# A change to a kernel

A Trainium2 kernel in Tile for eight cores. Each change is traced through the code before it is run; then its result is given, and at the end why.

## The reference

~~~python
import numpy as np
import jax
import jax.numpy as jnp
def _softmax(x, axis=-1):
    return jax.nn.softmax(x, axis=axis)
def _gelu(x):
    return jax.nn.gelu(x, approximate=True)
def _silu(x):
    return jax.nn.silu(x)
def _sigmoid(x):
    return jax.nn.sigmoid(x)
def _layernorm(x, axis=-1, eps=1e-05):
    m = jnp.mean(x, axis=axis, keepdims=True)
    v = jnp.var(x, axis=axis, keepdims=True)
    return (x - m) / jnp.sqrt(v + eps)
def _scatter_add(tgt, idx, src, axis=0):
    return tgt.at[idx].add(src)
def _segment_sum(src, seg, n):
    return jax.ops.segment_sum(src, seg, n)
kernel_name = 'mk_xattn_ffn_d1_seqx_r4_37f202'
def setup_float32(seed: int=0):
    np.random.seed(seed)
    _w = jnp.asarray
    def _rec_inputs():
        import jax
        import jax.numpy as jnp
        _rk = jax.random.key(0)
        x = -0.0003929 + 0.9999 * jax.random.normal(jax.random.fold_in(_rk, 1), (8, 112, 256), jnp.float32)
        _lenS = 112 - jax.random.randint(jax.random.fold_in(_rk, 7), (8,), 0, max(1, 112 // 4) + 1, jnp.int32)
        _lenS2 = 375 - jax.random.randint(jax.random.fold_in(_rk, 8), (8,), 0, max(1, 375 // 4) + 1, jnp.int32)
        _ctx_1024P = jax.random.normal(jax.random.fold_in(_rk, 11), (8, 16, 256), jnp.float32)
        _ctx_1024c = jax.random.dirichlet(jax.random.fold_in(_rk, 511), 0.3 * jnp.ones((16,), jnp.float32), (8, 375))
        _ctx_1024t = jnp.einsum('bsk,bkd->bsd', _ctx_1024c, _ctx_1024P)
        _ctx_1024t = _ctx_1024t * jax.lax.rsqrt(jnp.mean(jnp.square(_ctx_1024t)) + 1e-12) * 0.953939
        ctx_1024 = 4.13588e-05 + 0.999923 * (_ctx_1024t + 0.3 * jax.random.normal(jax.random.fold_in(_rk, 611), (8, 375, 256), jnp.float32))
        return (x, ctx_1024)
    x, ctx_1024 = _rec_inputs()
    def _L0_xattn_setup():
        import jax, jax.numpy as jnp
        import numpy as np
        key = jax.random.key(0)
        k1, k2 = jax.random.split(key)
        B, L, V, D = (8, 512, 256, 256)
        hidden_states = jax.random.normal(k1, (B, L, D), dtype=jnp.float32)
        visual_hidden_state = jax.random.normal(k2, (B, V, D), dtype=jnp.float32)
        return {'hidden_states': hidden_states, 'visual_hidden_state': visual_hidden_state}
    _L0_xattn_all = _L0_xattn_setup()
    _L0_xattn_in = {k: v for k, v in _L0_xattn_all.items() if k in ()}
    del _L0_xattn_all
    def _L0_ffn_setup():
        import jax, jax.numpy as jnp
        import numpy as np
        NUM_EXPERTS = 8
        N_EMBD = 256
        D_FF = 4 * N_EMBD
        B, S = (4, 512)
        key = jax.random.key(0)
        ks = jax.random.split(key, 6)
        x = jax.random.normal(ks[0], (B, S, N_EMBD), dtype=jnp.float32)
        gate_w = jax.random.normal(ks[1], (N_EMBD, NUM_EXPERTS), dtype=jnp.float32) * 0.02
        w1 = jax.random.normal(ks[2], (NUM_EXPERTS, N_EMBD, D_FF), dtype=jnp.float32) * 0.02
        b1 = jnp.zeros((NUM_EXPERTS, D_FF), dtype=jnp.float32)
        w2 = jax.random.normal(ks[3], (NUM_EXPERTS, D_FF, N_EMBD), dtype=jnp.float32) * 0.02
        b2 = jnp.zeros((NUM_EXPERTS, N_EMBD), dtype=jnp.float32)
        return {'x': x, 'gate_w': gate_w, 'w1': w1, 'b1': b1, 'w2': w2, 'b2': b2}
    _L0_ffn_all = _L0_ffn_setup()
    _L0_ffn_in = {k: v for k, v in _L0_ffn_all.items() if k in ('gate_w', 'w1', 'b1', 'w2', 'b2')}
    del _L0_ffn_all
    return {'x': x, 'ctx_1024': ctx_1024, 'L0_ffn_gate_w': _L0_ffn_in['gate_w'], 'L0_ffn_w1': _L0_ffn_in['w1'], 'L0_ffn_b1': _L0_ffn_in['b1'], 'L0_ffn_w2': _L0_ffn_in['w2'], 'L0_ffn_b2': _L0_ffn_in['b2']}
def reference_float32(x, ctx_1024, L0_ffn_gate_w, L0_ffn_w1, L0_ffn_b1, L0_ffn_w2, L0_ffn_b2):
    import jax
    import jax.numpy as jnp
    def _L0_xattn_ref(hidden_states, visual_hidden_state):
        import jax, jax.numpy as jnp
        import numpy as np
        scores = jnp.einsum('bld,bvd->blv', hidden_states, visual_hidden_state)
        probs = jax.nn.softmax(scores, axis=-1)
        return jnp.einsum('blv,bvd->bld', probs, visual_hidden_state)
    def _L0_ffn_ref(x, gate_w, w1, b1, w2, b2):
        import jax, jax.numpy as jnp
        import numpy as np
        NUM_EXPERTS = 8
        N_EMBD = 256
        D_FF = 4 * N_EMBD
        B, S = (4, 512)
        Bb, Ss, D = x.shape
        x_flat = x.reshape(-1, D)
        router_logits = x_flat @ gate_w
        router_probs = jax.nn.softmax(router_logits, axis=-1)
        expert_idx = jnp.argmax(router_probs, axis=-1)
        expert_w = jnp.take_along_axis(router_probs, expert_idx[:, None], axis=1)[:, 0]
        out = jnp.zeros_like(x_flat)
        for e in range(NUM_EXPERTS):
            h = jax.nn.gelu(x_flat @ w1[e] + b1[e], approximate=False)
            y = h @ w2[e] + b2[e]
            sel = expert_idx == e
            out = out + jnp.where(sel, expert_w, 0.0)[:, None] * y
        return out.reshape(Bb, Ss, D)
    x = x + _L0_xattn_ref(_layernorm(x, axis=-1), ctx_1024)
    x = x + _L0_ffn_ref(_layernorm(x, axis=-1), L0_ffn_gate_w, L0_ffn_w1, L0_ffn_b1, L0_ffn_w2, L0_ffn_b2)
    return x
_drawn_inputs = setup_float32
def setup_float32(seed=0):
    import zlib
    import numpy as np
    out = dict(_drawn_inputs(seed))
    spreads = {'L0_ffn_b1': (0.0, 0.8), 'L0_ffn_b2': (0.0, 0.678)}
    factors = {'L0_ffn_gate_w': 3.27, 'L0_ffn_w1': 4.435, 'L0_ffn_w2': 4.143}
    for name, (base, spread) in spreads.items():
        noise = np.random.default_rng([zlib.crc32(name.encode()), seed]).standard_normal(out[name].shape)
        drawn = base * np.exp(spread * noise) if base else spread * noise
        out[name] = jnp.asarray(drawn.astype(out[name].dtype))
    for name, factor in factors.items():
        out[name] = (out[name] * factor).astype(out[name].dtype)
    return out
def setup_inputs():
    return {k: jnp.asarray(v).astype(jnp.bfloat16) for k, v in setup_float32(0).items()}
def reference(**inputs):
    out = reference_float32(**{k: v.astype(jnp.float32) for k, v in inputs.items()})
    return jax.tree.map(lambda v: v.astype(jnp.bfloat16), out)
~~~

## The kernel

This version passes the check below.

~~~python
from concourse import mybir
from concourse.replica_groups import CoreAddress, get_dma_mask_from_physical, logical_to_physical_core_id
F32 = mybir.dt.float32
F16 = mybir.dt.float16
BF = mybir.dt.bfloat16
U32 = mybir.dt.uint32
I32 = mybir.dt.int32
ACTF = mybir.ActivationFunctionType
OP = mybir.AluOpType
AX = mybir.AxisListType
T, D, V, E, FF = 112, 256, 375, 8, 1024
NB, JB = 2, 16
NP = NB - 1
EX = 2 * JB + 2 + E
H = D // 2
VP, VJ = 125, 3
G = E + 1
EPS = 1e-5
US = 64.0
NARM = 512
ALL8 = ("core_a", "core_b", "hbm")
def input_shard_spec():
    return {
        "x": (ALL8, None, None),
        "ctx_1024": (ALL8, None, None),
        "L0_ffn_w1": (ALL8, None, None),
        "L0_ffn_b1": (ALL8, None),
        "L0_ffn_w2": (ALL8, None, None),
    }
def peer_masks(chip, node):
    phys = [logical_to_physical_core_id(8 * chip + r, node) for r in range(8)]
    return [get_dma_mask_from_physical(phys[r], phys[0]) for r in range(1, 8)]
def kernel(tc, ins, outs):
    nc = tc.nc
    x_in, ctx_in = ins["x"], ins["ctx_1024"]
    gw_in = ins["L0_ffn_gate_w"]
    w1_in, b1_in, w2_in, b2_in = (ins["L0_ffn_" + n] for n in ("w1", "b1", "w2", "b2"))
    out = outs[0]
    pe, dve, act, pool = nc.tensor, nc.vector, nc.scalar, nc.gpsimd
    with (
        tc.sbuf_pool(name="sb", bufs=1) as sb,
        tc.psum_pool(name="ps", bufs=1) as ps,
    ):
        recvb = sb.tile([128, E, EX], BF, name="recvb")
        recvp = sb.tile([128, NP, D], BF, name="recvp")
        yr = sb.tile([128, D], BF, name="yr")
        yl = [sb.tile([128, NP, H], BF, name=f"yl{h}") for h in range(2)]
        near = sb.tile([T, 3, D], BF, name="near")
        far = [sb.tile([T, 2, D], BF, name=f"far{i}") for i in range(2)]
        shared = [t[:] for t in (recvb, recvp, yr, *yl)] + [near[:], *(t[:] for t in far)]
        def bank(n, shape, dt, name):
            return ps.tile(shape, dt, name=name, tag=f"b{n}")
        def dummies(*widths):
            d_ps = bank(4, [128, 512], F32, "d_ps")
            for cols in widths:
                pe.matmul(d_ps[:, :cols], lhsT=zeros[:, :128], rhs=zeros[:, :cols], start=True, stop=True)
        with (
            tc.collective(replica_groups=[list(range(8))], shared_outs=shared, sems=8) as cc,
            tc.manual_schedule(),
        ):
            zeros = sb.tile([128, 512], BF, name="zeros")
            dve.memset(zeros[:], 0.0)
            x_sb = sb.tile([T, D], BF, name="x_sb")
            nc.sync.dma_start(out=x_sb[:], in_=x_in[0])
            ctx = sb.tile([VP, VJ, D], BF, name="ctx")
            nc.scalar.dma_start(out=ctx[:], in_=ctx_in[0].rearrange("(p j) d -> p j d", j=VJ))
            gw = sb.tile([128, 2, E], BF, name="gw")
            nc.sync.dma_start(out=gw[:], in_=gw_in[:, :].rearrange("(k p) e -> p k e", p=128))
            b1r = sb.tile([128, 128], BF, name="b1r")
            dve.memset(b1r[:], 0.0)
            nc.sync.dma_start(out=b1r[:8, :], in_=b1_in[0].rearrange("(c p) -> c p", p=128))
            b2a = sb.tile([128, D], BF, name="b2a")
            dve.memset(b2a[:], 1.0)
            nc.sync.dma_start(out=b2a[:E, :], in_=b2_in[:, :])
            w1 = sb.tile([128, 2, FF], BF, name="w1")
            for k in range(2):
                for h in range(2):
                    fs = slice(h * FF // 2, (h + 1) * FF // 2)
                    nc.sync.dma_start(out=w1[:, k, fs], in_=w1_in[0, k * 128:(k + 1) * 128, fs])
            w2 = sb.tile([128, 8, D], BF, name="w2")
            for lo, hi in ((0, 2), (2, 5), (5, 8)):
                nc.sync.dma_start(out=w2[:, lo:hi, :],
                                  in_=w2_in[0, lo * 128:hi * 128, :].rearrange("(c p) d -> p c d", p=128))
            act.preload_act_table_set("natural_log_exp_and_others")
            avg = sb.tile([128, 128], BF, name="avg")
            dve.memset(avg[:], 1.0 / D)
            ident = sb.tile([128, 128], BF, name="ident")
            pool.memset(ident[:], 1.0)
            pool.affine_select(out=ident[:], in_=ident[:], compare_op=OP.is_equal, fill=0.0,
                               base=0, pattern=[[-1, 128]], channel_multiplier=1)
            mhalf = sb.tile([T, 1], F32, name="mhalf")
            dve.memset(mhalf[:], -0.5)
            mone = sb.tile([T, 1], F32, name="mone")
            dve.memset(mone[:], -1.0)
            ones_h = sb.tile([1, 128], F16, name="ones_h")
            dve.memset(ones_h[:], 1.0)
            ones_t = sb.tile([T, 128], F16, name="ones_t")
            dve.memset(ones_t[:], 1.0)
            gg = sb.tile([128, 2, 2, G], F16, name="gg")
            dve.memset(gg[:, :, 0, E:G], 1.0 / (D * US))
            dve.memset(gg[:, :, 1, E:G], 0.0)
            identh = sb.tile([128, 128], F16, name="identh")
            dve.tensor_copy(out=identh[:], in_=ident[:])
            utri = sb.tile([T, T], F16, name="utri")
            pool.memset(utri[:], 1.0)
            pool.affine_select(out=utri[:], in_=utri[:], compare_op=OP.is_ge, fill=0.0,
                               base=0, pattern=[[1, T]], channel_multiplier=-1)
            iota_e = sb.tile([T, E], U32, name="iota_e")
            pool.iota(iota_e[:], pattern=[[1, E]], base=0, channel_multiplier=0)
            base_e = sb.tile([1, E], F16, name="base_e")
            pool.iota(base_e[:], pattern=[[128, E]], base=0, channel_multiplier=0,
                      allow_small_or_imprecise_dtypes=True)
            dummies(512, 512, 512, 512, 512, 128, 128, 128)
            st1 = sb.tile([T, 6], F32, name="st1")
            dve.bn_stats(out=st1[:], in_=x_sb[:])
            mv1 = sb.tile([T, 2], F32, name="mv1")
            dve.bn_aggr(out=mv1[:], in_=st1[:])
            xch = sb.tile([T, D], F16, name="xch")
            dve.tensor_scalar(out=xch[:], in0=x_sb[:], scalar1=mv1[:, 0:1], scalar2=None, op0=OP.subtract)
            xcl = sb.tile([T, D], F16, name="xcl")
            dve.scalar_tensor_tensor(out=xcl[:], in0=x_sb[:], scalar=mv1[:, 0:1], in1=xch[:],
                                     op0=OP.subtract, op1=OP.subtract)
            rs1 = sb.tile([T, 1], F32, name="rs1")
            pool.tensor_scalar(out=rs1[:], in0=mv1[:, 1:2], scalar1=EPS, scalar2=None, op0=OP.add)
            pool.tensor_tensor(out=rs1[:], in0=rs1[:], in1=mhalf[:], op=OP.pow)
            nrs1 = sb.tile([T, 1], F32, name="nrs1")
            pool.tensor_scalar(out=nrs1[:], in0=rs1[:], scalar1=-1.0, scalar2=None, op0=OP.mult)
            ohr = sb.tile([T, 128], F16, name="ohr")
            pool.memset(ohr[:], 0.0)
            pool.tensor_scalar(out=ohr[:, E:E + 1], in0=mv1[:, 0:1], scalar1=1.0, scalar2=None, op0=OP.mult)
            pool.tensor_tensor(out=ohr[:, E + 1:E + 2], in0=mv1[:, 0:1], in1=ohr[:, E:E + 1], op=OP.subtract)
            iota_s = sb.tile([T, NB, E, JB], F16, name="iota_s")
            pool.iota(iota_s[:], pattern=[[2 * JB, NB], [128, E], [1, JB]], base=1, channel_multiplier=0,
                      allow_small_or_imprecise_dtypes=True)
            qid = sb.tile([128, NP, 128], F16, name="qid")
            pool.iota(qid[:], pattern=[[-JB, NP], [1, 128]], base=0, channel_multiplier=0,
                      allow_small_or_imprecise_dtypes=True)
            qidt = sb.tile([128, NP, E, JB], F16, name="qidt")
            pool.iota(qidt[:], pattern=[[-JB, NP], [0, E], [-1, JB]], base=0, channel_multiplier=1,
                      allow_small_or_imprecise_dtypes=True)
            offr = sb.tile([128, E + 1], F32, name="offr")
            pool.memset(offr[:], 0.0)
            ones_e = sb.tile([128, E], F32, name="ones_e")
            pool.memset(ones_e[:], 1.0)
            before = sb.tile([128, E], F32, name="before")
            pool.memset(before[:], 1.0)
            pool.affine_select(out=before[:], in_=before[:], compare_op=OP.is_ge, fill=0.0,
                               base=-JB, pattern=[[-JB, E]], channel_multiplier=1)
            srow = sb.tile([128, 1], F32, name="srow")
            pool.iota(srow[:], pattern=[[0, 1]], base=0, channel_multiplier=1, allow_small_or_imprecise_dtypes=True)
            ctxT = sb.tile([128, 2, VJ, VP], BF, name="ctxT")
            cps = [bank(k, [128, VJ, 128], BF, f"c_ps{k}") for k in range(2)]
            xh_ps, xl_ps = (bank(n, [128, 2, T], F16, f"xt_ps{n}") for n in (2, 3))
            for k in range(2):
                for j in range(VJ):
                    pe.transpose(cps[k][:, j, :VP], ctx[:, j, k * 128:(k + 1) * 128], ident[:VP, :VP])
                if k == 0:
                    for kk in range(2):
                        pe.transpose(xh_ps[:, kk, :], xch[:, kk * 128:(kk + 1) * 128], identh[:T, :T])
            gm_ps = bank(5, [128, E], F32, "gm_ps")
            for k in range(2):
                pe.matmul(gm_ps[:], lhsT=avg[:], rhs=gw[:, k, :], start=(k == 0), stop=(k == 1))
            for k in range(2):
                pe.transpose(xl_ps[:, k, :], xcl[:, k * 128:(k + 1) * 128], identh[:T, :T])
            xhT = sb.tile([128, 2, T], F16, name="xhT")
            act.copy(out=ctxT[:, 0, :, :], in_=cps[0][:, :, :VP])
            dve.tensor_copy(out=xhT[:], in_=xh_ps[:])
            dve.tensor_copy(out=ctxT[:, 1, :, :], in_=cps[1][:, :, :VP])
            xlT = sb.tile([128, 2, T], F16, name="xlT")
            act.copy(out=xlT[:], in_=xl_ps[:])
            s_ps = bank(6, [T, VJ, VP], F32, "s_ps")
            for n, (lhs, k) in enumerate(((xhT, 0), (xhT, 1), (xlT, 0), (xlT, 1))):
                for js in ([slice(0, 1), slice(1, 2), slice(2, 3)] if n == 2 else [slice(0, VJ)]):
                    pe.matmul(s_ps[:, js, :], lhsT=lhs[:, k, :], rhs=ctxT[:, k, js, :], start=(n == 0), stop=(n == 3))
            gc = sb.tile([128, 2, E], F32, name="gc")
            dve.tensor_tensor(out=gc[:], in0=gw[:], in1=gm_ps[:, None, :].broadcast_to([128, 2, E]), op=OP.subtract)
            dve.tensor_copy(out=gg[:, :, 0, :E], in_=gc[:])
            dve.tensor_tensor(out=gg[:, :, 1, :E], in0=gc[:], in1=gg[:, :, 0, :E], op=OP.subtract)
            cg_ps = bank(7, [VP, VJ, 2, G], F32, "cg_ps")
            for j in range(VJ):
                for k in range(2):
                    pe.matmul(cg_ps[:, j, :, :], lhsT=ctxT[:, k, j, :], rhs=gg[:, k, :, :], start=(k == 0), stop=(k == 1))
            xg_ps = bank(0, [T, 2, G], F32, "xg_ps")
            for k in range(2):
                pe.matmul(xg_ps[:], lhsT=xhT[:, k, :], rhs=gg[:, k, :, :], start=(k == 0), stop=False)
            for k in range(2):
                pe.matmul(xg_ps[:, 0, :], lhsT=xlT[:, k, :], rhs=gg[:, k, 0, :], start=False, stop=(k == 1))
            nmx = sb.tile([T, 1], F32, name="nmx")
            junk = sb.tile([T, VJ, VP], BF, name="junk")
            dve.tensor_scalar(out=junk[:], in0=s_ps[:], scalar1=nrs1[:], scalar2=3.0e38,
                              op0=OP.mult, op1=OP.min, accum_out=nmx[:])
            prob = sb.tile([T, VJ, VP], F16, name="prob")
            ssum = sb.tile([T, 1], F32, name="ssum")
            act.activation(out=prob[:], in_=s_ps[:], func=ACTF.Exp, bias=nmx[:], scale=rs1[:], accum_out=ssum[:])
            cg = sb.tile([VP, VJ, G], F32, name="cg")
            dve.tensor_reduce(out=cg[:], in_=cg_ps[:].rearrange("p j h g -> p j g h"), op=OP.add, axis=AX.X)
            cgs = sb.tile([VP, VJ, 2, G], F16, name="cgs")
            dve.tensor_copy(out=cgs[:, :, 0, :], in_=cg[:])
            dve.tensor_tensor(out=cgs[:, :, 1, :], in0=cg[:], in1=cgs[:, :, 0, :], op=OP.subtract)
            xl = sb.tile([T, G], F32, name="xl")
            dve.tensor_reduce(out=xl[:], in_=xg_ps[:].rearrange("p h g -> p g h"), op=OP.add, axis=AX.X)
            pT_ps = [bank(1, [VP, 2, T], F16, "pT_ps0"), bank(2, [VP, 1, T], F16, "pT_ps1")]
            for j in range(VJ):
                pe.transpose(pT_ps[j // 2][:, j % 2, :], prob[:, j, :], identh[:T, :T])
            dgh = sb.tile([T, T], F16, name="dgh")
            dve.tensor_scalar(out=dgh[:], in0=identh[:T, :T], scalar1=ssum[:], scalar2=None, op0=OP.mult)
            es = sb.tile([T, 1], F32, name="es")
            pool.tensor_scalar(out=es[:], in0=ssum[:], scalar1=ssum[:], scalar2=EPS / US ** 2, op0=OP.mult, op1=OP.mult)
            u_ps = bank(5, [T, D], F32, "u_ps")
            pe.matmul(u_ps[:], lhsT=dgh[:], rhs=xch[:], start=True, stop=False)
            pe.matmul(u_ps[:], lhsT=dgh[:], rhs=xcl[:], start=False, stop=False)
            pT = sb.tile([VP, VJ, T], F16, name="pT")
            dve.tensor_copy(out=pT[:, 0:2, :], in_=pT_ps[0][:])
            act.copy(out=pT[:, 2:3, :], in_=pT_ps[1][:])
            brow = sb.tile([128, 1], F32, name="brow")
            dve.tensor_reduce(out=brow[:], in_=before[:], op=OP.add, axis=AX.X)
            jrow = sb.tile([128, 1], F32, name="jrow")
            dve.scalar_tensor_tensor(out=jrow[:], in0=brow[:], scalar=-float(JB), in1=srow[:], op0=OP.mult, op1=OP.add)
            pool.tensor_scalar(out=qid[:], in0=qid[:], scalar1=jrow[:], scalar2=None, op0=OP.subtract)
            lp_ps = bank(7, [T, G], F32, "lp_ps")
            for j in range(VJ):
                for n in range(2):
                    pe.matmul(lp_ps[:], lhsT=pT[:, j, :], rhs=cgs[:, j, n, :],
                              start=(j + n == 0), stop=(j + n == VJ))
            for j in range(VJ):
                pe.matmul(u_ps[:], lhsT=pT[:, j, :], rhs=ctx[:, j, :], start=False, stop=(j == VJ - 1))
            def preset(h_ps, c):
                n = h_ps.shape[1]
                pe.matmul(h_ps[:], lhsT=b1r[:], rhs=ident[:, c:c + n, None].broadcast_to([128, n, 128]),
                          start=True, stop=False)
            lg = sb.tile([T, G], F32, name="lg")
            dve.scalar_tensor_tensor(out=lg[:], in0=xl[:], scalar=ssum[:], in1=lp_ps[:], op0=OP.mult, op1=OP.add)
            mx8 = sb.tile([T, 8], F32, name="mx8")
            dve.max(out=mx8[:], in_=lg[:, :E])
            md2 = sb.tile([T, 1], F32, name="md2")
            dve.scalar_tensor_tensor(out=md2[:], in0=lg[:, E:G], scalar=lg[:, E:G], in1=es[:],
                                     op0=OP.mult, op1=OP.subtract)
            nm2 = sb.tile([T, 1], F32, name="nm2")
            pool.tensor_scalar(out=nm2[:], in0=lg[:, E:G], scalar1=-1.0, scalar2=None, op0=OP.mult)
            lgm = sb.tile([T, E], F32, name="lgm")
            pool.tensor_scalar(out=lgm[:], in0=lg[:, :E], scalar1=mx8[:, 0:1], scalar2=1.0 / US,
                               op0=OP.subtract, op1=OP.mult)
            ix8 = sb.tile([T, 8], U32, name="ix8")
            dve.max_index(out=ix8[:], in_max=mx8[:], in_values=lg[:, :E])
            oneh = sb.tile([T, E], F16, name="oneh")
            dve.tensor_tensor(out=oneh[:], in0=iota_e[:], in1=ix8[:, 0:1].broadcast_to([T, E]), op=OP.is_equal)
            pos_ps = bank(6, [T, E], F32, "pos_ps")
            pe.matmul(pos_ps[:], lhsT=ones_h[:, :T], rhs=base_e[:], start=True, stop=False)
            hb_ps = [bank(n, [128, 4, 128], F32, f"hb_ps{n}") for n in range(2)]
            preset(hb_ps[0], 0)
            dummies(128)
            pe.matmul(pos_ps[:], lhsT=utri[:], rhs=oneh[:], start=False, stop=True)
            cnt_ps = bank(3, [128, E], F32, "cnt_ps")
            pe.matmul(cnt_ps[:], lhsT=ones_t[:], rhs=oneh[:], start=True, stop=True)
            sq = sb.tile([T, D], F32, name="sq")
            vs2 = sb.tile([T, 1], F32, name="vs2")
            act.activation(out=sq[:], in_=u_ps[:], func=ACTF.Square, scale=D ** -0.5 / US, accum_out=vs2[:])
            lnv = sb.tile([T, 1], F32, name="lnv")
            act.activation(out=lnv[:], in_=md2[:], func=ACTF.Ln, bias=vs2[:], scale=-1.0)
            rs2 = sb.tile([T, 1], F32, name="rs2")
            act.activation(out=rs2[:], in_=lnv[:], func=ACTF.Exp, scale=-0.5)
            xc2 = sb.tile([T, D], F16, name="xc2")
            junk8 = sb.tile([T, E], F32, name="junk8")
            slot = sb.tile([T, 1], F32, name="slot")
            dve.tensor_tensor_reduce(out=junk8[:], in0=pos_ps[:], in1=oneh[:], scale=1.0, scalar=0.0,
                                     op0=OP.mult, op1=OP.add, accum_out=slot[:])
            act.activation(out=xc2[:], in_=u_ps[:], func=ACTF.Identity, bias=nm2[:], scale=1.0 / US)
            wsum = sb.tile([T, 1], F32, name="wsum")
            act.activation(out=junk8[:], in_=lgm[:], func=ACTF.Exp, scale=rs2[:], accum_out=wsum[:])
            rw = sb.tile([T, 1], F32, name="rw")
            pool.tensor_tensor(out=rw[:], in0=wsum[:], in1=mone[:], op=OP.pow)
            msgb = sb.tile([128, E, EX], BF, name="msgb")
            P = sb.tile([T, NB, E, JB], F16, name="P")
            for bs in (slice(0, 1), slice(1, NB)):
                dve.tensor_scalar(out=P[:, bs], in0=iota_s[:, bs], scalar1=slot[:], scalar2=rs2[:],
                                  op0=OP.is_equal, op1=OP.mult)
            dve.tensor_scalar(out=msgb[:, :, 2 * JB:2 * JB + 2], in0=cnt_ps[:, :, None].broadcast_to([128, E, 2]),
                              scalar1=-float(JB), scalar2=0.0, op0=OP.add, op1=OP.max)
            dve.tensor_scalar(out=msgb[:, :, 2 * JB + 2:], in0=cnt_ps[:, None, :].broadcast_to([128, E, E]),
                              scalar1=-float(JB), scalar2=0.0, op0=OP.add, op1=OP.max)
            rsum = sb.tile([T, 1], F32, name="rsum")
            dve.reciprocal(out=rsum[:], in_=ssum[:])
            preset(hb_ps[1], 4)
            hp_ps = [None] * 4
            def pool_bank(n, p):
                hp_ps[p] = bank(n, [128, 2, 128], F32, f"hp_ps{p}")
                preset(hp_ps[p], 2 * p)
            dummies(128)
            pool_bank(2, 0)
            g_ps = [bank(n, [128, E, JB], F32, f"g_ps{n}") for n in (4, 6)]
            for k in range(2):
                pe.matmul(g_ps[k][:], lhsT=xc2[:, k * 128:(k + 1) * 128], rhs=P[:, 0], start=True, stop=True)
            gp_ps = [bank(n, [128, D], F32, f"gp_ps{n}") for n in (7,)]
            for i in range(NP):
                pe.matmul(gp_ps[i][:], lhsT=P[:, 1 + i], rhs=xc2[:], start=True, stop=True)
            act.copy(out=msgb[:, :, :JB], in_=g_ps[0][:])
            dve.tensor_copy(out=msgb[:, :, JB:2 * JB], in_=g_ps[1][:])
            cc.remote_dma_broadcast_einops(recvb[:], msgb[:], remote_sem=cc.sems[0], rearrange="R p S f -> S p R f")
            msgp = sb.tile([128, NP, D], BF, name="msgp")
            act.copy(out=msgp[:, 0, :], in_=gp_ps[0][:])
            for i in range(NP):
                cc.remote_dma_broadcast_einops(recvp[:, i, :], msgp[:, i, :], remote_sem=cc.sems[6],
                                               rearrange="R (S a) f -> S (R a) f")
            cc.wait_inc(cc.sems[0], 16, acquire=[recvb[:]])
            cc.wait_inc(cc.sems[6], 16 * NP, acquire=[recvp[:]])
            act.preload_act_table(ACTF.Gelu)
            Pw = sb.tile([T, NB, E, JB], F16, name="Pw")
            dve.tensor_scalar(out=Pw[:], in0=iota_s[:], scalar1=slot[:], scalar2=rw[:], op0=OP.is_equal, op1=OP.mult)
            dve.tensor_scalar(out=ohr[:, :E], in0=oneh[:], scalar1=rw[:], scalar2=None, op0=OP.mult)
            pool_bank(6, 3)
            dummies(128)
            pool_bank(7, 2)
            pool_bank(3, 1)
            off = sb.tile([128, 1], F32, name="off")
            ovj = sb.tile([128, E], F32, name="ovj")
            dve.tensor_tensor_reduce(out=ovj[:], in0=recvb[:, :, 2 * JB], in1=before[:], scale=1.0, scalar=0.0,
                                     op0=OP.mult, op1=OP.add, accum_out=off[:])
            pack = sb.tile([128, NP, 128], BF, name="pack")
            dve.tensor_scalar(out=pack[:], in0=qid[:], scalar1=off[:], scalar2=None, op0=OP.is_equal)
            x2h = sb.tile([T, D], F16, name="x2h")
            dve.tensor_scalar(out=x2h[:], in0=u_ps[:], scalar1=rsum[:], scalar2=None, op0=OP.mult)
            hb = [sb.tile([128, 2, 128], BF, name=f"hb{p}") for p in range(4)]
            hp = [sb.tile([128, 2, 128], BF, name=f"hp{p}") for p in range(4)]
            xp = [sb.tile([128, 128], BF, name=f"xp{k}") for k in range(2)]
            def up(h_ps, c, k, rhs):
                n = h_ps[0].shape[1]
                pe.matmul(h_ps[c // n][:, c % n, :], lhsT=w1[:, k, c * 128:(c + 1) * 128], rhs=rhs,
                          start=False, stop=(k == 1 and c % n == n - 1))
            def up_b(cs):
                for c in cs:
                    for k in range(2):
                        up(hb_ps, c, k, recvb[:, :, k * JB:(k + 1) * JB])
                    if c % 4 == 3:
                        for p in (c // 2 - 1, c // 2):
                            act.activation(out=hb[p][:], in_=hb_ps[c // 4][:, 2 * (p % 2):2 * (p % 2) + 2, :],
                                           func=ACTF.Gelu)
            up_b(range(4))
            xp_ps = bank(4, [128, 2, 128], F32, "xp_ps")
            for k in range(2):
                for i in range(NP):
                    pe.matmul(xp_ps[:, k, :], lhsT=recvp[:, i, k * 128:(k + 1) * 128], rhs=pack[:, i, :],
                              start=(i == 0), stop=(i == NP - 1))
            for k in range(2):
                dve.tensor_copy(out=xp[k][:], in_=xp_ps[:, k, :])
            up_b(range(4, 8))
            unpack = sb.tile([128, NP, E, JB], BF, name="unpack")
            dve.tensor_tensor_scan(out=offr[:, 1:], data0=ones_e[:], data1=recvb[:, :, 2 * JB], initial=0.0,
                                   op0=OP.mult, op1=OP.add)
            dve.tensor_tensor(out=unpack[:], in0=qidt[:],
                              in1=offr[:, None, :E, None].broadcast_to([128, NP, E, JB]), op=OP.is_equal)
            yb_ps = bank(5, [128, D], F32, "yb_ps")
            def down_b(cs):
                for c in cs:
                    pe.matmul(yb_ps[:], lhsT=hb[c // 2][:, c % 2, :], rhs=w2[:, c, :], start=(c == 0), stop=(c == 7))
            yp_ps = [bank(h, [128, H], F32, f"yp_ps{h}") for h in range(2)]
            def down_p(cs):
                for h in range(2):
                    for c in cs:
                        pe.matmul(yp_ps[h][:], lhsT=hp[c // 2][:, c % 2, :], rhs=w2[:, c, h * H:(h + 1) * H],
                                  start=(c == 0), stop=(c == 7))
            down_b([0])
            for hf in range(2):
                for k in range(2):
                    for c in range(4 * hf, 4 * hf + 4):
                        up(hp_ps, c, k, xp[k][:])
                        if k and c % 2:
                            act.activation(out=hp[c // 2][:], in_=hp_ps[c // 2][:], func=ACTF.Gelu)
            down_b(range(1, 4))
            for p in range(4):
                down_p([2 * p, 2 * p + 1])
            down_b(range(4, 8))
            cnts = recvb[0:1, :, 2 * JB + 2:]
            tot = sb.tile([1, E], F32, name="tot")
            dve.tensor_reduce(out=tot[:], in_=cnts.rearrange("p b e -> p e b"), op=OP.add, axis=AX.X)
            dve.tensor_scalar(out=tot[:], in0=tot[:], scalar1=-float(128 - NP * JB), scalar2=None, op0=OP.add)
            most = sb.tile([1, 3], F32, name="most")
            dve.tensor_reduce(out=most[:, 0:1], in_=cnts, op=OP.max, axis=AX.XY)
            dve.tensor_reduce(out=most[:, 1:2], in_=tot[:], op=OP.max, axis=AX.X)
            dve.tensor_scalar(out=most[:, 2:3], in0=most[:, 0:1], scalar1=-float(JB), scalar2=None, op0=OP.add)
            most_i = sb.tile([1, 2], I32, name="most_i")
            for i in range(2):
                dve.tensor_reduce(out=most_i[:, i:i + 1], in_=most[:, i:i + 2], op=OP.max, axis=AX.X)
            yp = [sb.tile([128, H], BF, name=f"yp{h}") for h in range(2)]
            dve.tensor_copy(out=yp[0][:], in_=yp_ps[0][:])
            act.copy(out=yp[1][:], in_=yp_ps[1][:])
            yb = sb.tile([128, D], BF, name="yb")
            act.copy(out=yb[:], in_=yb_ps[:])
            cc.remote_dma_broadcast_einops(yr[:], yb[:], remote_sem=cc.sems[1], rearrange="R (S a) f -> S (R a) f")
            cc.wait_inc(cc.sems[1], 16, acquire=[yr[:]])
            un_ps = [bank(n, [128, NP, H], F32, f"un_ps{h}") for h, n in enumerate((2, 3))]
            un = [sb.tile([128, NP, H], BF, name=f"un{h}") for h in range(2)]
            for h in range(2):
                for i in range(NP):
                    pe.matmul(un_ps[h][:, i, :], lhsT=unpack[:, i, :], rhs=yp[h][:], start=True, stop=True)
            PT = sb.tile([128, NB + 1, T], F16, name="PT")
            pt_ps = bank(6, [128, NB + 1, T], F16, "pt_ps")
            for i in range(NB):
                pe.transpose(pt_ps[:, i, :], Pw[:, i, :, :], identh[:T, :T])
            pe.transpose(pt_ps[:, NB, :], ohr[:], identh[:T, :T])
            dve.tensor_copy(out=un[0][:], in_=un_ps[0][:])
            act.copy(out=un[1][:], in_=un_ps[1][:])
            for h in range(2):
                cc.remote_dma_broadcast_einops(yl[h][:].rearrange("p i d -> p (i d)"), un[h][:].rearrange("p i d -> p (i d)"),
                                               remote_sem=cc.sems[2 + h], rearrange="R (S a) f -> S (R a) f")
                cc.wait_inc(cc.sems[2 + h], 16, acquire=[yl[h][:]])
            dve.tensor_copy(out=PT[:], in_=pt_ps[:])
            orT = PT[:, NB, :]
            o_ps = [bank(n, [T, H], F32, f"o_ps{h}") for h, n in enumerate((7, 4))]
            hs = [slice(h * H, (h + 1) * H) for h in range(2)]
            for h in range(2):
                pe.matmul(o_ps[h][:], lhsT=identh[:T, :T], rhs=x2h[:, hs[h]], start=True, stop=False)
            for h in range(2):
                pe.matmul(o_ps[h][:], lhsT=orT, rhs=b2a[:, hs[h]], start=False, stop=False)
            for h in range(2):
                pe.matmul(o_ps[h][:], lhsT=PT[:, 0, :], rhs=yr[:, hs[h]], start=False, stop=False)
            res = sb.tile([T, D], BF, name="res")
            for h in range(2):
                for i in range(NP):
                    pe.matmul(o_ps[h][:], lhsT=PT[:, 1 + i, :], rhs=yl[h][:, i, :], start=False, stop=(i == NP - 1))
                if h == 0:
                    dve.tensor_copy(out=res[:, hs[h]], in_=o_ps[h][:])
                else:
                    act.copy(out=res[:, hs[h]], in_=o_ps[h][:])
            pad = sb.tile([T, D], BF, name="pad")
            masks = [bin(m).count("1") for m in peer_masks(0, 0)]
            for arm in tc.SwitchCoreId([mybir.EngineType.Pool, mybir.EngineType.SP], n=NARM):
                rank = arm.logical % 8
                if rank == 0:
                    nc.sync.dma_start(out=out[0], in_=res[:])
                    cc.wait_inc(cc.sems[4], 2 * sum(masks[:3]), acquire=[near[:]])
                    nc.sync.dma_start(out=out[1:4, :, :].rearrange("r p f -> p r f"), in_=near[:])
                    for i in range(2):
                        rs = slice(4 + 2 * i, 6 + 2 * i)
                        cc.wait_inc(cc.sems[5 + 2 * i], sum(masks[3 + 2 * i:5 + 2 * i]), acquire=[far[i][:]])
                        nc.sync.dma_start(out=out[rs, :, :].rearrange("r p f -> p r f"), in_=far[i][:])
                else:
                    for t in (msgb[0:1, 0, 0:1], msgp[0:1, 0, 0:1], yb[0:1, 0:1],
                              un[0][0:1, 0, 0:1], un[1][0:1, 0, 0:1]):
                        pool.memset(t, 0.0)
                    phys = logical_to_physical_core_id(arm.logical - rank, arm.node_id_4)
                    to = CoreAddress.from_physical(phys)
                    dst = near[:, rank - 1, :] if rank < 4 else far[rank // 2 - 2][:, rank % 2, :]
                    sem = cc.sems[3 + (1 if rank < 4 else 2 if rank < 6 else 4)]
                    if rank >= 4:
                        w = H if rank < 6 else D
                        pool.tensor_copy(out=pad[:, :w], in_=res[:, :w])
                    for part in ([slice(0, H), slice(H, D)] if rank < 4 else [slice(0, D)]):
                        cc.remote_dma(dst[:, part], res[:, part], remote_sem=sem, pid=to.pnc,
                                      routing_id=to.rid, dma_engine_mask=get_dma_mask_from_physical(arm.pa.phys, phys))
        def again(first, nb, pooled):
            recv2 = sb.tile([128, E, 2, nb, JB], BF, name=f"recv2_{nb}")
            yr2 = sb.tile([128, nb, D], BF, name=f"yr2_{nb}")
            every2 = sb.tile([T, E, D], BF, name=f"every2_{nb}")
            with tc.collective(replica_groups=[list(range(8))], shared_outs=[recv2[:], yr2[:], every2[:]], sems=3) as cc:
                iota2 = sb.tile([T, nb, E, JB], F16, name=f"iota2_{nb}")
                pool.iota(iota2[:], pattern=[[JB, nb], [128, E], [1, JB]], base=first, channel_multiplier=0,
                          allow_small_or_imprecise_dtypes=True)
                P2 = sb.tile([T, nb, E, JB], F16, name=f"P2_{nb}")
                dve.tensor_scalar(out=P2[:], in0=iota2[:], scalar1=slot[:], scalar2=rs2[:],
                                  op0=OP.is_equal, op1=OP.mult)
                Pw2 = sb.tile([T, nb, E, JB], F16, name=f"Pw2_{nb}")
                dve.tensor_scalar(out=Pw2[:], in0=iota2[:], scalar1=slot[:], scalar2=rw[:],
                                  op0=OP.is_equal, op1=OP.mult)
                msg2 = sb.tile([128, E, 2, nb, JB], BF, name=f"msg2_{nb}")
                groups = [slice(a, min(a + 3, nb)) for a in range(0, nb, 3)]
                for k in range(2):
                    for a, bs in enumerate(groups):
                        g2_ps = bank(a, [128, bs.stop - bs.start, E, JB], F32, f"g2_ps_{nb}")
                        pe.matmul(g2_ps[:], lhsT=xc2[:, k * 128:(k + 1) * 128], rhs=P2[:, bs], start=True, stop=True)
                        dve.tensor_copy(out=msg2[:, :, k, bs, :].rearrange("p e i j -> p i e j"), in_=g2_ps[:])
                cc.remote_dma_broadcast_einops(recv2[:].rearrange("p r k i j -> p r (k i j)"),
                                               msg2[:].rearrange("p s k i j -> p s (k i j)"),
                                               remote_sem=cc.sems[0], rearrange="R p S f -> S p R f")
                cc.wait_inc(cc.sems[0], 16, acquire=[recv2[:]])
                PT2 = sb.tile([128, nb, T], F16, name=f"PT2_{nb}")
                pt2_ps = bank(6, [128, nb, T], F16, f"pt2_ps_{nb}")
                for i in range(nb):
                    pe.transpose(pt2_ps[:, i, :], Pw2[:, i, :, :], identh[:T, :T])
                dve.tensor_copy(out=PT2[:], in_=pt2_ps[:])
                b1_ps = bank(3, [128, 8], F32, f"b1_ps_{nb}")
                pe.matmul(b1_ps[:], lhsT=b1r[:], rhs=ident[:, :8], start=True, stop=True)
                b1T = sb.tile([128, 8], F32, name=f"b1T_{nb}")
                dve.tensor_copy(out=b1T[:], in_=b1_ps[:])
                y2_ps = [bank(n, [128, 2, D], F32, f"y2_ps{n}_{nb}") for n in (4, 5, 7)[:(nb + 1) // 2]]
                hT2 = [sb.tile([128, nb, 128], BF, name=f"hT2{c}_{nb}") for c in range(8)]
                for c in range(8):
                    for a, bs in enumerate(groups):
                        h2_ps = bank(a, [128, bs.stop - bs.start, E, JB], F32, f"h2_ps_{nb}")
                        for k in range(2):
                            pe.matmul(h2_ps[:], lhsT=w1[:, k, c * 128:(c + 1) * 128],
                                      rhs=recv2[:, :, k, bs, :].rearrange("p r i j -> p i r j"),
                                      start=(k == 0), stop=(k == 1))
                        act.activation(out=hT2[c][:, bs, :], in_=h2_ps[:].rearrange("p i r j -> p i (r j)"),
                                       func=ACTF.Gelu, bias=b1T[:, c:c + 1], scale=1.0)
                yb2 = sb.tile([128, nb, D], BF, name=f"yb2_{nb}")
                for i in range(nb):
                    for c in range(8):
                        pe.matmul(y2_ps[i // 2][:, i % 2, :], lhsT=hT2[c][:, i, :], rhs=w2[:, c, :],
                                  start=(c == 0), stop=(c == 7))
                for i in range(nb):
                    dve.tensor_copy(out=yb2[:, i, :], in_=y2_ps[i // 2][:, i % 2, :])
                cc.remote_dma_broadcast_einops(yr2[:].rearrange("p i d -> p (i d)"),
                                               yb2[:].rearrange("p i d -> p (i d)"), remote_sem=cc.sems[1],
                                               rearrange="R (S a) f -> S (R a) f")
                cc.wait_inc(cc.sems[1], 16, acquire=[yr2[:]])
                o2_ps = bank(2, [T, D], F32, f"o2_ps_{nb}")
                pe.matmul(o2_ps[:], lhsT=identh[:T, :T], rhs=x2h[:], start=True, stop=False)
                pe.matmul(o2_ps[:], lhsT=orT, rhs=b2a[:], start=False, stop=False)
                pe.matmul(o2_ps[:], lhsT=PT[:, 0, :], rhs=yr[:], start=False, stop=False)
                if pooled:
                    for h in range(2):
                        for i in range(NP):
                            pe.matmul(o2_ps[:, hs[h]], lhsT=PT[:, 1 + i, :], rhs=yl[h][:, i, :], start=False, stop=False)
                for i in range(nb):
                    pe.matmul(o2_ps[:], lhsT=PT2[:, i, :], rhs=yr2[:, i, :], start=False, stop=(i == nb - 1))
                res2 = sb.tile([T, D], BF, name=f"res2_{nb}")
                dve.tensor_copy(out=res2[:], in_=o2_ps[:])
                cc.remote_dma_broadcast_einops(every2[:], res2[:], remote_sem=cc.sems[2],
                                               repeat="R p f -> S p R f")
                cc.wait_inc(cc.sems[2], 16, acquire=[every2[:]])
                nc.sync.dma_start(out=out[:, :, :].rearrange("r p f -> p r f"), in_=every2[:])
        with tc.manual_schedule():
            over = nc.values_load(most_i[0:1, 0:1])
            with tc.If(over > 0):
                worse = nc.values_load(most_i[0:1, 1:2])
                with tc.If(worse > 1000):
                    again(JB + 1, 6, False)
                with tc.If(worse < 1000):
                    again(JB + 1, 1, True)
~~~

## The check

Each version is built for the chip and then run in the instruction-level simulator with its race detector on. The run must end, and the outputs must be finite and agree with the reference within bounds. A version can fail by a data race, a semaphore race, a deadlock, NaN or inf, wrong values, a read of memory that it has not written, or a refusal by the build. The simulator fills memory that was never written with NaN and refuses most reads of bytes that still belong to an earlier tile. Tile gives a tile its slot at its first write; tiles of one tag take their slots in the order in which the code first writes them, while other ready work may be reordered; a deadlock over slots is found when the kernel is built. The race detector takes semaphore waits and drains, with what follows from them, as order. Queue order serves between TensorE's matmuls and transposes, except in the row-tile case below; on another engine it does not order a compute instruction's write after an earlier compute instruction's read, whatever the distance. It also counts as data races, when nothing orders them, two engines on one PSUM bank and 32-partition quadrant, reads included; two matmuls from different row tiles of one tiling mode into one bank and quadrant; and two Pool instructions in which different Q7 cores both read or both write the same 16 partitions, the cores being counted from each operand's start partition. A wait on an engine's compute instruction covers its earlier compute instructions. Most reads of SBUF or PSUM bytes last written under another tensor's name are refused, padding included.

## Change 1, to the kernel above

~~~diff
--- before.py
+++ after.py
@@ -9,7 +9,7 @@
 OP = mybir.AluOpType
 AX = mybir.AxisListType
 T, D, V, E, FF = 112, 256, 375, 8, 1024
-NB, JB = 2, 16
+NB, JB = 3, 16
 NP = NB - 1
 EX = 2 * JB + 2 + E
 H = D // 2
@@ -55,7 +55,7 @@
             for cols in widths:
                 pe.matmul(d_ps[:, :cols], lhsT=zeros[:, :128], rhs=zeros[:, :cols], start=True, stop=True)
         with (
-            tc.collective(replica_groups=[list(range(8))], shared_outs=shared, sems=8) as cc,
+            tc.collective(replica_groups=[list(range(8))], shared_outs=shared, sems=NB + 5) as cc,
             tc.manual_schedule(),
         ):
             zeros = sb.tile([128, 512], BF, name="zeros")
@@ -130,7 +130,7 @@
             pool.tensor_scalar(out=ohr[:, E:E + 1], in0=mv1[:, 0:1], scalar1=1.0, scalar2=None, op0=OP.mult)
             pool.tensor_tensor(out=ohr[:, E + 1:E + 2], in0=mv1[:, 0:1], in1=ohr[:, E:E + 1], op=OP.subtract)
             iota_s = sb.tile([T, NB, E, JB], F16, name="iota_s")
-            pool.iota(iota_s[:], pattern=[[2 * JB, NB], [128, E], [1, JB]], base=1, channel_multiplier=0,
+            pool.iota(iota_s[:], pattern=[[JB, NB], [128, E], [1, JB]], base=1, channel_multiplier=0,
                       allow_small_or_imprecise_dtypes=True)
             qid = sb.tile([128, NP, 128], F16, name="qid")
             pool.iota(qid[:], pattern=[[-JB, NP], [1, 128]], base=0, channel_multiplier=0,
@@ -290,7 +290,7 @@
             g_ps = [bank(n, [128, E, JB], F32, f"g_ps{n}") for n in (4, 6)]
             for k in range(2):
                 pe.matmul(g_ps[k][:], lhsT=xc2[:, k * 128:(k + 1) * 128], rhs=P[:, 0], start=True, stop=True)
-            gp_ps = [bank(n, [128, D], F32, f"gp_ps{n}") for n in (7,)]
+            gp_ps = [bank(n, [128, D], F32, f"gp_ps{n}") for n in (7, 3)]
             for i in range(NP):
                 pe.matmul(gp_ps[i][:], lhsT=P[:, 1 + i], rhs=xc2[:], start=True, stop=True)
             act.copy(out=msgb[:, :, :JB], in_=g_ps[0][:])
@@ -298,6 +298,7 @@
             cc.remote_dma_broadcast_einops(recvb[:], msgb[:], remote_sem=cc.sems[0], rearrange="R p S f -> S p R f")
             msgp = sb.tile([128, NP, D], BF, name="msgp")
             act.copy(out=msgp[:, 0, :], in_=gp_ps[0][:])
+            dve.tensor_copy(out=msgp[:, 1, :], in_=gp_ps[1][:])
             for i in range(NP):
                 cc.remote_dma_broadcast_einops(recvp[:, i, :], msgp[:, i, :], remote_sem=cc.sems[6],
                                                rearrange="R (S a) f -> S (R a) f")
@@ -427,20 +428,20 @@
                 rank = arm.logical % 8
                 if rank == 0:
                     nc.sync.dma_start(out=out[0], in_=res[:])
-                    cc.wait_inc(cc.sems[4], 2 * sum(masks[:3]), acquire=[near[:]])
+                    cc.wait_inc(cc.sems[NB + 1], 2 * sum(masks[:3]), acquire=[near[:]])
                     nc.sync.dma_start(out=out[1:4, :, :].rearrange("r p f -> p r f"), in_=near[:])
                     for i in range(2):
                         rs = slice(4 + 2 * i, 6 + 2 * i)
-                        cc.wait_inc(cc.sems[5 + 2 * i], sum(masks[3 + 2 * i:5 + 2 * i]), acquire=[far[i][:]])
+                        cc.wait_inc(cc.sems[NB + 2 + 2 * i], sum(masks[3 + 2 * i:5 + 2 * i]), acquire=[far[i][:]])
                         nc.sync.dma_start(out=out[rs, :, :].rearrange("r p f -> p r f"), in_=far[i][:])
                 else:
-                    for t in (msgb[0:1, 0, 0:1], msgp[0:1, 0, 0:1], yb[0:1, 0:1],
+                    for t in (msgb[0:1, 0, 0:1], msgp[0:1, 0, 0:1], msgp[0:1, 1, 0:1], yb[0:1, 0:1],
                               un[0][0:1, 0, 0:1], un[1][0:1, 0, 0:1]):
                         pool.memset(t, 0.0)
                     phys = logical_to_physical_core_id(arm.logical - rank, arm.node_id_4)
                     to = CoreAddress.from_physical(phys)
                     dst = near[:, rank - 1, :] if rank < 4 else far[rank // 2 - 2][:, rank % 2, :]
-                    sem = cc.sems[3 + (1 if rank < 4 else 2 if rank < 6 else 4)]
+                    sem = cc.sems[NB + (1 if rank < 4 else 2 if rank < 6 else 4)]
                     if rank >= 4:
                         w = H if rank < 6 else D
                         pool.tensor_copy(out=pad[:, :w], in_=res[:, :w])
@@ -482,10 +483,11 @@
                 b1T = sb.tile([128, 8], F32, name=f"b1T_{nb}")
                 dve.tensor_copy(out=b1T[:], in_=b1_ps[:])
                 y2_ps = [bank(n, [128, 2, D], F32, f"y2_ps{n}_{nb}") for n in (4, 5, 7)[:(nb + 1) // 2]]
+                hbanks = (0, 1) if nb > 2 else (0, 1, 5, 7)
                 hT2 = [sb.tile([128, nb, 128], BF, name=f"hT2{c}_{nb}") for c in range(8)]
                 for c in range(8):
                     for a, bs in enumerate(groups):
-                        h2_ps = bank(a, [128, bs.stop - bs.start, E, JB], F32, f"h2_ps_{nb}")
+                        h2_ps = bank(hbanks[(c * len(groups) + a) % len(hbanks)], [128, bs.stop - bs.start, E, JB], F32, f"h2_ps_{nb}")
                         for k in range(2):
                             pe.matmul(h2_ps[:], lhsT=w1[:, k, c * 128:(c + 1) * 128],
                                       rhs=recv2[:, :, k, bs, :].rearrange("p r i j -> p i r j"),
@@ -523,7 +525,7 @@
             over = nc.values_load(most_i[0:1, 0:1])
             with tc.If(over > 0):
                 worse = nc.values_load(most_i[0:1, 1:2])
-                with tc.If(worse > 1000):
+                with tc.If(worse > NP * JB):
                     again(JB + 1, 6, False)
-                with tc.If(worse < 1000):
-                    again(JB + 1, 1, True)
+                with tc.If(worse < NP * JB + 1):
+                    again(NB * JB + 1, 1, True)
~~~

### Trace

1. The hunks, in diff order.
- `NB, JB = 3, 16`: NP becomes 2. It resizes recvp, yl, iota_s, qid, qidt, P, msgp, Pw, pack, unpack, un, un_ps, pt_ps and PT. EX stays 42.
- `sems=NB + 5`: 8 semaphores.
- `iota_s`: outer step goes from 32 to 16.
- `gp_ps`: a second tile, in bank 3.
- A DVE copy of gp_ps[1] into msgp[:, 1, :].
- Semaphore indices NB+1, NB+2+2i and NB+k.
- A Pool memset of msgp[0:1, 1, 0:1].
- `hbanks` for h2_ps.
- Branch limits 32 and 33, and `again(NB * JB + 1, 1, True)`.

2. Semaphores. Waiters on rank 0 use NB+1 = 4, then 5 and 7. Senders use 3+1 = 4, 3+2 = 5 and 3+4 = 7. Does an index collide? Indices 0, 1, 2, 3 (`sems[2 + h]`) and 6 belong to the broadcasts, so the indices equal the old ones, and 8 semaphores suffice. The near wait is still `2 * sum(masks[:3])`, matching two parts per sender.

3. Semaphore 6 now takes two broadcasts, i = 0 and 1, before one wait for `16 * NP` = 32. Can the wait pass early? The Trainium skill's DMA page warns that two DMAs sharing one semaphore can satisfy a partial count. Here the only wait is for the whole 32, all that both broadcasts add, so it cannot be met while either is incomplete. No later use of sems[6] exists. `acquire=[recvp[:]]` covers both halves, and neither half was written earlier.

4. Which slots does the fast path cover? `slot` is 128e plus an inclusive count. Blocks were 1..16 and 33..48; they are now 1..16, 17..32 and 33..48. The largest value is 1 + 32 + 896 + 15 = 944, exact in F16. Experts are 128 apart, so blocks do not mix.

5. Packing. `qid` = q − 16i, less jrow = p mod 16. `pack` is one where q = off + 16i + j, with off the overflow (count above 16) of earlier ranks. Overflow index 16i + j matches slot 17 + 16i + j: block i=0 holds 17..32 and i=1 holds 33..48. Example: rank 0 overflow 5, rank 1 overflow 20. Rank 0 fills q 0..4, rank 1 fills 5..20 from i=0 and 21..24 from i=1. Can ghost slots corrupt a row? A ghost slot's msgp row is P.T @ xc2 with zero P, hence zero, and every msgp row is written. The sum over i in xp_ps is harmless.

6. xp_ps accumulation: k=0 runs start at i=0 and stop at i=1, then k=1 starts in the same bank. The second start clears bits, not data, and the k=0 group is closed. This holds by the PSUM page of the Trainium skill.

7. Unpacking. `qidt` = p − 16i − j equals offr[e], where offr starts at 0 and the scan gives the exclusive sum. Ghost columns pick other ranks' rows, but `Pw` is zero for those slots at the receiver, and the rows are finite. The `in1` broadcast is now [128, 2, 8, 16] with steps 0, 1, 0: three free dims. Is that too many? The Trainium skill gives tensor_tensor three 3-D patterns, with the partition count carried apart from the element pairs, so three free dims fit.

8. PSUM sizes at NP=2: un_ps 2·128·4 = 1024 B; pt_ps 4·112·2 = 896 B; gp_ps 1024 B. Each fits 2 KiB. `PT[:, NB, :]` is index 3 of 4, so orT and the transposed blocks line up.

9. Bank 3 in code order: xt_ps3, cnt_ps, gp_ps3, hp_ps1, un_ps1, then b1_ps in `again`. Can gp_ps3 block for ever? It needs the two DVE reads of cnt_ps, which precede it on DVE and need only cnt_ps. Then pool_bank(3, 1) needs the new `dve.tensor_copy(out=msgp[:, 1, :], in_=gp_ps[1][:])`. That copy needs the gp matmul, earlier on the PE queue, and stands on DVE before `Pw` and the recvb reads. PE reaches pool_bank(3, 1) after (6,3), dummies and (7,2), which need the g_ps copies and the ACT copy. No cycle. DVE reads PSUM and writes SBUF, which is legal; Tile's tile release separates DVE's read from PE's next write.

10. msgp: ACT writes half 0 and DVE half 1, disjoint. The broadcast loop follows both in code, so each source half is written first. The added memset makes a non-zero rank order a write behind the second send, as the first does for its own. It is on partition 0, like its neighbours, so one Q7 core handles them.

11. Final output. `o_ps` loops i=0,1 with PT[:, 1+i] and yl[h][:, i], stop at i=1. The yl sends flatten (i d) to 256 on both sides. Good.

12. `hbanks`. For nb=6, groups are two and `(c*2 + a) % 2` = a, so banks are 0 and 1 as before. For nb=1, banks run 0,1,5,7 over c=0..3 and again over c=4..7. Does y2_ps collide? For nb=1 the slice `(4, 5, 7)[:1]` is bank 4 only. Earlier owners: bank 5 yb_ps, read by the ACT copy to yb; bank 7 o_ps0, read by the DVE copy to res. Both readers come earlier and wait for nothing in `again`. In the nb=6 block, banks 5 and 7 hold y2 tiles, read into yb2 before that block ends. c=4 in bank 0 waits only on the gelu of c=0. Each group ends with its own stop, and o2_ps is bank 2. No cycle.

13. Branch limits. tot = sum of overflow − 96; most[2] = maximum overflow − 16. `over > 0` is true if any count passes 16, so the fallback still runs. worse ≤ 32 means sum ≤ 128 and overflow ≤ 48, hence count ≤ 64: pooled covers 17..48, and `again(49, 1, True)` covers 49..64. Real rows satisfy off + index < sum ≤ 128, so none falls off the pack. worse > 32 takes slots 17..112 with nb=6 and pooled False: no slot counted twice, none missed. The integer limits 32 and 33 are complementary.

14. Do cores agree on the branch? `cnts` is the full E×E table on partition 0, received by everyone, so the choice is common. The counts are at most 112, exact in BF.

15. If the nb=6 branch is taken, its arithmetic is that of the printed code: iota2 from 17 with six blocks reaches 112; g2_ps with three blocks is 1536 B; pt2_ps is 6·112·2 = 1344 B; y2_ps 2048 B. All fit. SBUF growth is a few KiB in tiles that sum far below the limit.

16. Weighing. No fault was found. The riskiest new access is the bank-3 gp_ps tile between cnt_ps and hp_ps1, closed by the DVE copy placed before any DVE work waiting on remote data. Next is the shared semaphore 6, closed by the wait for the full `16 * NP`. The forecast is that the version passes.

Verdict before the run: it passes the check (chance of passing: 87 in 100).

### Result

The version passed the check.

## Why change 1 passed

A near version gave wrong values:

~~~text
AssertionError: relative error 2.268833e-01 > 2e-2
assert 0.2268832967981206 < 0.02
~~~

From that version to this one (the hunks that bear on the fault; 6 others are left out):

~~~diff
--- before.py
+++ after.py
@@ -10,5 +10,5 @@
 AX = mybir.AxisListType
 T, D, V, E, FF = 112, 256, 375, 8, 1024
-NB, JB = 2, 16
+NB, JB = 3, 16
 NP = NB - 1
 EX = 2 * JB + 2 + E
@@ -131,5 +131,5 @@
             pool.tensor_tensor(out=ohr[:, E + 1:E + 2], in0=mv1[:, 0:1], in1=ohr[:, E:E + 1], op=OP.subtract)
             iota_s = sb.tile([T, NB, E, JB], F16, name="iota_s")
-            pool.iota(iota_s[:], pattern=[[2 * JB, NB], [128, E], [1, JB]], base=1, channel_multiplier=0,
+            pool.iota(iota_s[:], pattern=[[JB, NB], [128, E], [1, JB]], base=1, channel_multiplier=0,
                       allow_small_or_imprecise_dtypes=True)
             qid = sb.tile([128, NP, 128], F16, name="qid")
@@ -522,8 +524,8 @@
         with tc.manual_schedule():
             over = nc.values_load(most_i[0:1, 0:1])
-            with tc.If(over > 1000):
+            with tc.If(over > 0):
                 worse = nc.values_load(most_i[0:1, 1:2])
-                with tc.If(worse > 1000):
+                with tc.If(worse > NP * JB):
                     again(JB + 1, 6, False)
-                with tc.If(worse < 1000):
-                    again(JB + 1, 1, True)
+                with tc.If(worse < NP * JB + 1):
+                    again(NB * JB + 1, 1, True)
~~~

The version holds because every slot number that holds a token is served by exactly one block. `pattern=[[JB, NB], [128, E], [1, JB]]` with base 1 gives 1..16, 17..32 and 33..48 for each expert. `tc.If(over > 0)` then runs the fallback as soon as any count passes 16. With `worse` at most 32, no count exceeds 64 and the overflow sum is at most 128, so `again(NB * JB + 1, 1, True)` adds 49..64. Above 32, `again(JB + 1, 6, False)` recomputes 17..112 without the pooled blocks.

The near version keeps the step `2 * JB` with two blocks, so it serves 1..16 and 33..48. Slots 17..32 were left to `again(JB + 1, 1, True)`, behind `tc.If(over > 1000)`. There `over` cannot pass 96 (largest overflow) or 8·96 − 112 = 656 (sum), so the branch is dead. Tokens in those slots keep their residual and `b2` term but get no expert product, which fits the finite relative error 2.268833e-01. The same step passes in the first kernel because `over > 0` lets the fallback add the gap. The rule comes from the code's own arithmetic. That contiguous blocks without a live fallback would suffice on these inputs is not run.

On a chip. No chip run of this version is shown, and a pass in the simulator leaves that open.

The trace in hindsight. Steps 4 and 13 decided it: the blocks 1..16, 17..32, 33..48, and the fallback ranges 49..64 or 17..112. Recounted: 1 + 32 + 896 + 15 = 944; 17 + 96 − 1 = 112; bank sizes 1024, 896, 1536, 1344 and 2048 bytes. 

Step 15's "sum far below the limit" rested on a guess, since no total was formed; the pass settles that the build finds room. Step 16 ranks bank 3 as riskiest, while the near version breaks on slot cover, which step 13 had closed. The pass also settles, for the checker, the bank 3 sequence and the 32-count wait on `cc.sems[6]`.

To carry over. When a change moves work between a fast path and a guarded fallback, list the index ranges each path serves, bound the guard's value from its formula, and confirm every index is served once on each branch that can run.
